# A change to a kernel

A Trainium2 kernel in raw Bass. Each change is traced through the code before it is run; then its result is given, and at the end why.

## The inputs

From the reference program:

~~~python
kernel_name = 'mk_adaln_d1_jaxref_r8_61d2ea'
~~~

The reference program's inputs, by name, type and shape:

~~~text
L0_attn_x: float32 [4, 512, 128]
L0_attn_Wd_q_w: float32 [128, 64]
L0_attn_Wd_q_b: float32 [64]
L0_attn_Wu_q_w: float32 [64, 128]
L0_attn_Wu_q_b: float32 [128]
L0_attn_Wq_r_w: float32 [64, 128]
L0_attn_Wq_r_b: float32 [128]
L0_attn_Wk_r_w: float32 [128, 128]
L0_attn_Wk_r_b: float32 [128]
L0_attn_Wd_kv_w: float32 [128, 64]
L0_attn_Wd_kv_b: float32 [64]
L0_attn_Wu_k_w: float32 [64, 128]
L0_attn_Wu_k_b: float32 [128]
L0_attn_Wu_v_w: float32 [64, 128]
L0_attn_Wu_v_b: float32 [128]
L0_attn_Wo_w: float32 [128, 128]
L0_attn_Wo_b: float32 [128]
L0_ffn_Wg: float32 [128, 8]
L0_ffn_W1: float32 [8, 128, 512]
L0_ffn_b1: float32 [8, 512]
L0_ffn_W2: float32 [8, 512, 128]
L0_ffn_b2: float32 [8, 128]
L0_c: float32 [4, 128]
L0_wmod: float32 [128, 768]
~~~

## The kernel

This version passes the check below. Parts that the changes do not touch are left out, as marked.

~~~python
import numpy as np
import concourse.bass as bass
from concourse import mybir
from contextlib import ExitStack
NB, L, D = 4, 512, 128
NT = NB * L
NH, HD = 16, 8
DC = 64
TC = L // 128
NS = NB * NH // 4
NE, FF, CAP = 8, 512, 2
TOP = NT * CAP // NE
FC = FF // 128
SC = TOP // 128
SCALE = 1.0 / 12.0
EPS = 1e-5
PART_Q = [0, 0, 0, 1, 1, 2]
PART_K = [1, 0, 2, 0, 1, 0]
PR = 8 * len(PART_Q)
HW = D + NE + D
ROUNDS = 15
CHUNKS, SLOT_BANK = ((0, 2), (2, NE)), (2, 6)
M_GA, M_SB, M_CB, M_GB = range(4)
def build(nc, t, out):
    fp32, bf16, fp16, i32 = mybir.dt.float32, mybir.dt.bfloat16, mybir.dt.float16, mybir.dt.int32
    ACT = mybir.ActivationFunctionType
    ALU = mybir.AluOpType
    AX = mybir.AxisListType
    ds = bass.ds
    qs_dram = nc.dram_tensor("q_parts", [NB, len(PART_Q), 2, HD, 8, L], bf16, kind="Internal").ap()
    ks_dram = nc.dram_tensor("k_parts", [NB, len(PART_Q), 2, HD, 8, L], bf16, kind="Internal").ap()
    logit_dram = nc.dram_tensor("logits", [NE, NT], fp32, kind="Internal").ap()
    rows_dram = nc.dram_tensor("rows", [NT, HW], fp32, kind="Internal").ap()
    ctx = ExitStack()
    with ctx:
        def sb(name, shape, dt=fp32):
            return ctx.enter_context(nc.sbuf_tensor(name, shape, dt))
        def sem(name):
            return ctx.enter_context(nc.semaphore(name))
        X = sb("X", [128, NB * TC, D])
# ... lines 41 to 45 left out
        bv_row = sb("bv_row", [128, D])
        bo_row = sb("bo_row", [128, D])
        cos_t = sb("cos_t", [D, L])
        sin_t = sb("sin_t", [D, L])
        wo = sb("wo", [D, D])
        wg = sb("wg", [D, NE])
        ident = sb("ident", [128, 128])
        se = sb("se", [D, 4, NB])
        modcol = sb("modcol", [D, 2, NB])
        modrow = sb("modrow", [128, NB, 4 * D])
        wo_g = sb("wo_g", [D, NB, D])
        bo_g = sb("bo_g", [128, NB, D])
        stat = sb("stat", [128, NB * TC, 6])
# ... lines 59 to 62 left out
        Vall = sb("Vall", [128, NB, 4, TC, 32])
        MQ, EK = (sb(n, [128, 2, 2, L], bf16) for n in ("MQ", "EK"))
        MK, EQ = (sb(n, [128, 2, 2, 2, L], bf16) for n in ("MK", "EQ"))
# ... lines 66 to 69 left out
        PT = big[:, :].rearrange("p (u j c q) -> p u j c q", u=2, j=4, c=TC)
        VA = sb("VA", [128, 2, TC, 4, 32])
# ... lines 72 to 74 left out
        def carve():
            at = [0]
            def view(*shape, dt=fp32):
                n = int(np.prod(shape)) * (4 if dt in (fp32, i32) else 2) // 4
                v = big[:, at[0]:at[0] + n]
                at[0] += n
                assert at[0] <= 2 * 4 * TC * L
                v = v if dt == fp32 else v.bitcast(dt)
                names = "abcd"[:len(shape)]
                return v.rearrange(f"p ({' '.join(names)}) -> p {' '.join(names)}", **dict(zip(names, shape)))
            return view
        view = carve()
# ... lines 87 to 90 left out
        kp, qp = view(2, 3, L, dt=bf16), view(2, 3, L, dt=bf16)
        def flat(buf, letters):
            axes = " ".join(letters)
            return buf[:].rearrange(f"p {axes} -> p ({axes})")
        x2 = X
        aT = flat(MQ, "abt").bitcast(fp32).rearrange("p (u t) -> p u t", t=L)
        mk_place = flat(MK, "abct").bitcast(fp32)
        xn2 = mk_place[:, 0:2 * L].rearrange("p (u c d) -> p u c d", u=2, c=TC)
        h2T = mk_place[:, 2 * L:4 * L].rearrange("p (u t) -> p u t", t=L)
        lgs = flat(Vall, "abcd")
        rw = sb("rw", [128, NB * TC, D + NE])
        rw_place = flat(rw, "ab")
        sgn, mag = (rw_place[:, i * 2 * NB * D:(i + 1) * 2 * NB * D].rearrange("p (b j d) -> p b j d", b=NB, j=2)
                    for i in range(2))
        ge = sb("ge", [128, NB * TC * NE])
        stat2, mv2 = sb("stat2", [128, NB * TC, 6]), sb("mv2", [128, NB * TC, 2])
        var2, rstd2 = sb("var2", [128, NB * TC]), sb("rstd2", [128, NB * TC])
        view = carve()
        NSEG = 128 // NE
        lg = view(128)
        sv, junk, gt, eq, ep, sel, pp = (view(128) for _ in range(7))
        cnt3, cnt_gt = (view(4, dt=fp16)[:, 0:w] for w in (3, 1))
        reach3, ge3 = view(3), view(3, 128)
        reached, lim, lim1 = (view(1) for _ in range(3))
        cand3, base, found = view(3, dt=i32), view(1, dt=i32), view(1, dt=i32)
        posi, posa, posb = (view(128, dt=i32) for _ in range(3))
# ... lines 117 to 122 left out
        view = carve()
# ... lines 124 to 130 left out
        ps = ctx.enter_context(nc.psum_tensor("ps", [128, 8, 512], fp32))
        l_x = [sem(f"l_x{b}") for b in range(NB)]
        l_id, l_w, l_tab, l_c = sem("l_id"), sem("l_w"), sem("l_tab"), sem("l_c")
# ... lines 134 to 151 left out
        s_sc, s_ex, s_va, s_pv, s_oe, s_ot, s_rs, s_no = (
            sem(n) for n in ("s_sc", "s_ex", "s_va", "s_pv", "s_oe", "s_ot", "s_rs", "s_no"))
        s_prep, s_gp, s_xb = sem("s_prep"), sem("s_gp"), sem("s_xb")
        s_aT, s_aTe, s_y, s_x2 = (sem(n) for n in ("s_aT", "s_aTe", "s_y", "s_x2"))
        s_st2, s_v2, s_r2, s_xn2, s_xm2, s_h2 = (
            sem(n) for n in ("s_st2", "s_v2", "s_r2", "s_xn2", "s_xm2", "s_h2"))
        s_h2t, s_h2e, s_lg, s_lge, s_gl, s_ge, s_g1, s_g = (
            sem(n) for n in ("s_h2t", "s_h2e", "s_lg", "s_lge", "s_gl", "s_ge", "s_g1", "s_g"))
        w_out, w_row = sem("w_out"), sem("w_row")
        w_gb = sem("w_gb")
        l_top, l_lg = sem("l_top"), sem("l_lg")
        s_cnt, s_tot, s_cand, s_sig, s_sel, s_selp, s_tk = (
            sem(n) for n in ("s_cnt", "s_tot", "s_cand", "s_sig", "s_sel", "s_selp", "s_tk"))
        s_one_ab, s_slot, s_idx, s_ones = sem("s_one_ab"), sem("s_slot"), sem("s_idx"), sem("s_ones")
        l_w1 = [sem(f"l_w1_{u}") for u in range(2)]
        l_w2 = [sem(f"l_w2_{u}") for u in range(2)]
        g_in = [sem(f"g_in{u}") for u in range(2)]
# ... lines 169 to 173 left out
        def _(sp):
# ... lines 175 to 177 left out
            for b in range(NB):
                sp.dma_start(X[:, b * TC:(b + 1) * TC, :],
                             t["x"][b].rearrange("(c p) d -> p c d", p=128)).then_inc(l_x[b], 16)
                if b < 3:
                    dst, src = ((w_x, "w_x"), (bcol, "bcol"), (w_ct, "w_ct"))[b]
                    sp.dma_start(dst[:], t[src]).then_inc(l_w, 16)
            sp.dma_start(cos_t[:], t["cos"]).then_inc(l_tab, 16)
            sp.dma_start(sin_t[:], t["sin"]).then_inc(l_tab, 16)
            sp.dma_start(bv_row[:], t["brow"][0:1, :].to_broadcast([128, D])).then_inc(l_tab, 16)
            sp.dma_start(bo_row[:], t["brow"][1:2, :].to_broadcast([128, D])).then_inc(l_tab, 16)
            sp.dma_start(wo[:], t["wo"]).then_inc(l_tab, 16)
            sp.dma_start(wg[:], t["wg"]).then_inc(l_tab, 16)
            for dst, src in ((b1c, "b1c"), (same_e, "same_e"), (lower, "lower"), (scale_t, "scale_t"), (cand_t, "cand_t"),
                             (iota32, "iota32"), (tok16, "tok16")):
                sp.dma_start(dst[:], t[src]).then_inc(l_top, 16)
            sp.dma_start(b2r[:], t["b2"].unsqueeze(0).to_broadcast([128, NE, D])).then_inc(l_top, 16)
            def store_parts(b, u):
                for buf, dram, order, done, w in ((kp, ks_dram, PART_K, s_kl, w_k),
                                                  (qp, qs_dram, PART_Q, s_ql, w_q)):
                    sp.wait_ge(done, b + 1)
                    places = dram[b].rearrange("j a d h t -> (a d h) j t")
                    for p in range(3):
                        at = [j for j in range(len(order)) if order[j] == p]
                        step = at[1] - at[0] if len(at) > 1 else 1
                        sp.dma_start(
                            places[:, at[0]:at[-1] + 1:step, :],
                            buf[:, u, p, :].unsqueeze(1).to_broadcast([128, len(at), L])).then_inc(w[u], 16)
            def load_group(s, kbuf, qbuf, slot, done):
                for buf, part in ((kbuf, ks_dram), (qbuf, qs_dram)):
                    for half in range(2):
                        if isinstance(s, int):
                            src = part[s // 4:s // 4 + 1, :, half, :, 2 * (s % 4):2 * (s % 4) + 2, :]
                        else:
                            src = part[ds(s // 4, 1), :, half, :, ds((s % 4) * 2, 2), :]
                        rows = slice(64 * half, 64 * half + PR)
                        sp.dma_start(buf[rows, slot, half] if buf in (MK, EQ) else buf[rows, slot],
                                     src.rearrange("o j d i t -> (o j) d (i t)")).then_inc(done, 16)
            def load_max(s, slot):
                sp.wait_ge(s_parts, s + 1)
                for half in range(2):
                    for p in range(3):
                        r = 64 * half + PR + p
                        sp.dma_start(EQ[r:r + 1, slot, half].rearrange("p i q -> p (i q)"),
                                     mxp[8 * half:8 * half + 8, slot, p, :]).then_inc(l_e[slot], 16)
            def step(s, u, more_max=True, more=True):
                if more_max:
                    sp.wait_ge(s_mx, 8 * (s + 2))
                    load_group(s + 3, MK, MQ, 1 - u, l_m[1 - u])
                if more:
                    if not (isinstance(s, int) and s == 0):
                        sp.wait_ge(s_sc, 16 * s)
                    load_group(s + 1, EK, EQ, 1 - u, l_e[1 - u])
                    load_max(s + 1, 1 - u)
# ... lines 231 to 257 left out
                    rows_dram[b * L:(b + 1) * L, D + NE:HW].rearrange("(c p) d -> p c d", p=128),
                    modrow[:, b:b + 1, M_GB * D:(M_GB + 1) * D].to_broadcast([128, TC, D])).then_inc(w_gb, 16)
            for b in range(NB):
                sp.wait_ge(s_x2, b + 1)
                sp.dma_start(out[b].rearrange("(c p) d -> p c d", p=128),
                             x2[:, b * TC:(b + 1) * TC, :]).then_inc(w_out, 16)
            sp.wait_ge(s_lge, NB)
            sp.dma_start(lg, lgs[0:NE, :]).then_inc(l_lg, 16)
            sp.wait_ge(s_g, 1)
            sp.dma_start(rows_dram[:, 0:D + NE].rearrange("(n p) d -> p n d", p=128), rw[:]).then_inc(w_row, 16)
            def load_expert(e, u):
                if isinstance(e, int):
                    a, b = t["w1"][e], t["w2"][e]
                else:
                    a = t["w1"][ds(e, 1)].rearrange("o h f -> (o h) f")
                    b = t["w2"][ds(e, 1)].rearrange("o f h -> (o f) h")
                    sp.wait_ge(s_up, (e - 1) * FC)
                sp.dma_start(w1s[:, u, :], a).then_inc(l_w1[u], 16)
                if not isinstance(e, int):
                    sp.wait_ge(s_dn, e - 1)
                sp.dma_start(w2s[:, u, :, :], b.rearrange("(c p) h -> p c h", p=128)).then_inc(l_w2[u], 16)
# ... lines 279 to 284 left out
        def _(pool):
            for s_ in (s_kt, s_qt, s_kf, s_u, s_qad, s_qf):
                pool.sem_inc(s_, 1)
            for s_ in (*w_k, *w_q):
                pool.sem_inc(s_, 16)
            nc.gpsimd.memset(mhalf[:], -0.5).then_inc(s_const, 1)
            pool.wait_ge(s_const, 1)
            for b in range(NB):
                t4 = slice(b * TC, (b + 1) * TC)
                pool.wait_ge(s_ln, b + 1)
                nc.gpsimd.tensor_tensor(rstd[:, t4], var[:, t4], mhalf[:, t4], ALU.pow).then_inc(s_rstd, 1)
            nc.gpsimd.memset(EK[:], 1.0).then_inc(s_one, 1)
            for buf in (MQ, MK, EQ):
                nc.gpsimd.memset(buf[:], 0.0).then_inc(s_one, 1)
            nc.gpsimd.memset(VA[:], 0.0).then_inc(s_prep, 1)
            pool.wait_ge(s_prep, 1)
            nc.gpsimd.memset(VA[:, :, :, :, HD:HD + 1], 1.0).then_inc(s_prep, 1)
            nc.gpsimd.memset(ones[:], 1.0).then_inc(s_ones, 1)
            with pool.Fori(0, NB // 2) as it:
                for u in range(2):
                    b = it * 2 + u
                    pool.wait_ge(s_qt, b + 2)
                    nc.gpsimd.tensor_tensor(qad[:], qcs[:], qss[:], ALU.add).then_inc(s_qad, 1)
                    pool.wait_ge(s_qad, b + 2)
                    pool.wait_ge(s_u, b + 2)
                    nc.gpsimd.tensor_tensor(qf[:], qad[:], qu[:], ALU.add).then_inc(s_qf, 1)
                    pool.wait_ge(s_qf, b + 2)
                    pool.wait_ge(s_qh, b + 1)
                    nc.gpsimd.tensor_tensor(qr[:], qf[:], qp[:, u, 0, :], ALU.subtract).then_inc(s_qr, 1)
                    pool.wait_ge(s_qm, b + 1)
                    nc.gpsimd.tensor_tensor(qp[:, u, 2, :], qr[:], qp[:, u, 1, :], ALU.subtract).then_inc(s_ql, 1)
            pool.wait_ge(s_prep, 2)
            def values(s, u):
                if not (isinstance(s, int) and s < 2):
                    pool.wait_ge(s_pv, s - 1)
                pool.sem_inc(s_held, 1)
                src = (Vall[:, s // 4, s % 4] if isinstance(s, int)
                       else Vall[:, ds(s // 4, 1), ds(s % 4, 1)].rearrange("p a b c d -> p (a b c) d"))
                nc.gpsimd.tensor_copy(VA[:, u, :, :, 0:HD],
                                      src.rearrange("p c (j d) -> p c j d", d=HD)).then_inc(s_va, 1)
            def max_parts(s, u):
                if not (isinstance(s, int) and s < 2):
                    pool.wait_ge(l_e[u], (s // 2) * 160)
                pool.wait_ge(s_mn, s + 1)
                pool.sem_inc(s_held, 1)
                nc.gpsimd.tensor_copy(mxp[:, u, 0, :], mxn[:]).then_inc(s_pp, 1)
                pool.wait_ge(s_pp, 3 * s + 1)
                nc.gpsimd.tensor_tensor(mxr[:], mxn[:], mxp[:, u, 0, :], ALU.subtract).then_inc(s_pp, 1)
                pool.wait_ge(s_pp, 3 * s + 2)
                pool.sem_inc(s_held, 1)
                nc.gpsimd.tensor_copy(mxp[:, u, 1, :], mxr[:]).then_inc(s_pp, 1)
                pool.wait_ge(s_pp, 3 * s + 3)
                nc.gpsimd.tensor_tensor(mxp[:, u, 2, :], mxr[:], mxp[:, u, 1, :],
# ... lines 338 to 354 left out
            def rstd_2(b):
                t4 = slice(b * TC, (b + 1) * TC)
                pool.wait_ge(s_v2, b + 1)
                nc.gpsimd.tensor_tensor(rstd2[:, t4], var2[:, t4], mhalf[:, 0:TC], ALU.pow).then_inc(s_r2, 1)
            def shift_2(b):
                pool.wait_ge(s_xm2, b + 1)
                nc.gpsimd.tensor_tensor(rw[:, b * TC:(b + 1) * TC, 0:D], xn2[:, b % 2],
                                        modrow[:, b:b + 1, M_SB * D:(M_SB + 1) * D].to_broadcast([128, TC, D]),
                                        ALU.add).then_inc(s_h2, 1)
# ... lines 364 to 372 left out
            def gather(e):
                if e >= 2:
                    pool.wait_ge(s_gg, e - 1)
                for c in range(SC):
                    pool.indirect_dma_start(
                        out=ex[:, e % 2, c, :], out_offset=None, in_=rows_dram,
                        in_offset=bass.IndirectOffsetOnAxis(ap=idx[:, e, c:c + 1], axis=0)).then_inc(g_in[e % 2], 16)
            def scatter(e):
                pool.wait_ge(s_yo, e + 1)
                if e > 0:
                    pool.wait_ge(w_sc[(e - 1) % 2], (e - 1) // 2 * 64 + 64)
                for c in range(SC):
                    pool.indirect_dma_start(
                        out=out_rows, out_offset=bass.IndirectOffsetOnAxis(ap=idx[:, e, c:c + 1], axis=0),
                        in_=ys[:, e % 2, c, :], in_offset=None, compute_op=ALU.add).then_inc(w_sc[e % 2], 16)
# ... lines 388 to 400 left out
        def _(act):
            act.wait_ge(l_c, 32)
            nc.scalar.activation(se[:, 0, :], cT[:], ACT.Exp, scale=-1.0).then_inc(s_silu, 1)
            def modrow_out(b):
                act.wait_ge(s_mod, b + 2)
                nc.scalar.activation(modrow[:, b, :], ps[:, 2 + b % 2, :], ACT.Copy).then_inc(s_modr, 1)
# ... lines 407 to 409 left out
            def h_out(b):
                act.wait_ge(s_T, b + 1)
                nc.scalar.activation(hT[:, b, :], ps[:, 6 + b % 2, :], ACT.Identity,
                                     bias=modcol[:, 0, b:b + 1], scale=modcol[:, 1, b:b + 1]).then_inc(s_hT, 1)
            def ct_out(b):
                act.wait_ge(s_CT, b + 1)
                nc.scalar.activation(ct[:, b, :], ps[:, b % 2, :], ACT.Identity, bias=bcol[:, 0:1]).then_inc(s_ct, 1)
            h_out(0)
            act.wait_ge(l_w, 48)
            for b in range(1, NB):
                h_out(b)
# ... lines 421 to 424 left out
            with act.Fori(0, NB // 2) as it:
                for u in range(2):
                    b = it * 2 + u
                    act.wait_ge(s_kf, b + 2)
                    act.wait_ge(w_k[u], it * 48 + 16)
                    nc.scalar.activation(kp[:, u, 0, :], kf[:], ACT.Copy).then_inc(s_kh, 1)
                    act.wait_ge(s_kr, b + 1)
                    nc.scalar.activation(kp[:, u, 1, :], kr[:], ACT.Copy).then_inc(s_km, 1)
                    act.wait_ge(s_qc, b + 1)
                    act.wait_ge(s_qf, b + 1)
                    nc.scalar.activation(qu[:], ps[:, 4, :], ACT.Identity, bias=bcol[:, 1:2]).then_inc(s_u, 1)
                    act.wait_ge(s_qf, b + 2)
                    act.wait_ge(w_q[u], it * 48 + 16)
                    nc.scalar.activation(qp[:, u, 0, :], qf[:], ACT.Copy).then_inc(s_qh, 1)
                    act.wait_ge(s_qr, b + 1)
                    nc.scalar.activation(qp[:, u, 1, :], qr[:], ACT.Copy).then_inc(s_qm, 1)
            def max_out(s):
                act.wait_ge(s_mt, s + 1)
                if not (isinstance(s, int) and s == 0):
                    act.wait_ge(s_parts, s)
                nc.scalar.activation(mxn[:], ps[0:16, 7, 0:128], ACT.Copy).then_inc(s_mn, 1)
            def out_copy(s):
                act.wait_ge(s_pv, s + 1)
                if not (isinstance(s, int) and s == 0):
                    act.wait_ge(s_ot, s)
                nc.scalar.activation(osb[:], ps[:, 6, :], ACT.Copy).then_inc(s_oe, 1)
            def gates_out(b):
                act.wait_ge(s_gl, b + 1)
                cols = slice(b * TC * NE, (b + 1) * TC * NE)
                nc.scalar.activation(ge[:, cols], ps[:, 1, cols], ACT.Exp, scale=-1.0).then_inc(s_ge, 1)
            def step(s, u, prev=True, more_max=True, gates=False):
                for n in range(16):
                    if n == 1 and prev:
                        out_copy(s - 2)
                    if n == 4 and more_max:
                        max_out(s + 1)
                    if n in (9, 14) and gates:
                        gates_out(0 if n == 9 else 1)
                    i, kc, half = n // 8, (n // 2) % 4, n % 2
                    if n == 0 and not (isinstance(s, int) and s < 2):
                        act.wait_ge(s_pv, s - 1)
                    act.wait_ge(s_sc, 16 * s + n + 1)
                    nc.scalar.activation(PT[:, u, 2 * i + half, kc, :], ps[:, 4 + half, :], ACT.Exp,
                                         scale=SCALE).then_inc(s_ex, 1)
            max_out(0)
            max_out(1)
            step(0, 0, prev=False, more_max=False)
            step(1, 1, prev=False)
            with act.Fori(1, NS // 2 - 1) as it:
                step(it * 2, 0)
                step(it * 2 + 1, 1)
            step(14, 0)
            step(15, 1, more_max=False, gates=True)
            out_copy(14)
            out_copy(15)
            gates_out(2)
            gates_out(3)
            act.wait_ge(l_lg, 16)
            nc.scalar.activation(sv, lg, ACT.Exp, scale=-1.0).then_inc(s_sig, 1)
            for n, (first, last) in enumerate(CHUNKS):
                act.wait_ge(s_slot, 3 * n + 1)
                cols = slice(first * 32, last * 32)
                nc.scalar.activation(slots[0:16, cols], ps[0:16, SLOT_BANK[n], cols], ACT.Copy).then_inc(s_slot, 1)
            act.wait_ge(l_top, 16 * 8)
            def gelu(e, u):
                if not (isinstance(e, int) and e < 2):
                    act.wait_ge(s_dn, e - 1)
                for f in range(FC):
                    act.wait_ge(s_up, e * FC + f + 1)
                    bias = b1c[:, e, f:f + 1] if isinstance(e, int) else b1c[:, ds(e, 1), f]
                    nc.scalar.activation(hid[:, u, f, :], ps[:, 1 + f, :], ACT.Gelu, bias=bias).then_inc(s_gelu, 1)
# ... lines 496 to 501 left out
        def _(dve):
            dve.wait_ge(s_silu, 1)
            nc.vector.tensor_scalar_add(se[:, 1, :], se[:, 0, :], 1.0).then_inc(s_silu, 1)
            dve.wait_ge(s_silu, 2)
            nc.vector.reciprocal(se[:, 2, :], se[:, 1, :]).then_inc(s_silu, 1)
            dve.wait_ge(s_silu, 3)
            nc.vector.tensor_tensor(se[:, 3, :], se[:, 2, :], cT[:], ALU.mult).then_inc(s_silu, 1)
            def moments(b):
                t4 = slice(b * TC, (b + 1) * TC)
                dve.wait_ge(l_x[b], 16)
                for n in range(b * TC, (b + 1) * TC):
                    ins = nc.vector.bn_stats(stat[:, n, :], X[:, n, :])
                ins.then_inc(s_stat, 1)
                dve.wait_ge(s_stat, 2 * b + 1)
                for n in range(b * TC, (b + 1) * TC):
                    ins = nc.vector.bn_aggr(mv[:, n, :], stat[:, n, :])
                ins.then_inc(s_stat, 1)
                dve.wait_ge(s_stat, 2 * b + 2)
                nc.vector.tensor_scalar_add(var[:, t4], mv[:, t4, 1], EPS).then_inc(s_ln, 1)
            def norm(b):
                dve.wait_ge(s_rstd, b + 1)
                for n in range(b * TC, (b + 1) * TC):
                    ins = nc.vector.tensor_scalar(xn[:, n, :], X[:, n, :], mv[:, n, 0:1], rstd[:, n:n + 1],
                                                  ALU.subtract, ALU.mult)
                ins.then_inc(s_xn, 1)
# ... lines 527 to 553 left out
            def values_out(b):
                dve.wait_ge(s_V, b + 1)
                nc.vector.tensor_tensor(
                    Vall[:, b], ps[:, 4 + b % 2, :].rearrange("p (c g d) -> p g c d", c=TC, g=4),
                    bv_row[:].rearrange("p (g d) -> p g d", g=4).unsqueeze(2).to_broadcast([128, 4, TC, 32]),
                    ALU.add).then_inc(s_vd, 1)
# ... lines 560 to 589 left out
            def normed(s):
                dve.wait_ge(s_ot, s + 1)
                o = ps[:, 7, :].rearrange("p (a d) -> p a d", d=32)
                nc.vector.reciprocal(rs[:].unsqueeze(2), o[:, :, HD:HD + 1]).then_inc(s_rs, 1)
                dve.wait_ge(s_rs, s + 1)
                dst = (An[:, s // 4, :, s % 4, :] if isinstance(s, int) else
                       An[:, ds(s // 4, 1), :, ds(s % 4, 1), :].rearrange("p a q g c -> p (a q g) c"))
                nc.vector.tensor_tensor(
                    dst.rearrange("p q (j d) -> p q j d", d=HD),
                    o.rearrange("p (q j) d -> p q j d", j=4)[:, :, :, 0:HD],
                    rs[:].rearrange("p (q j) -> p q j", j=4).unsqueeze(3).to_broadcast([128, TC, 4, HD]),
                    ALU.mult).then_inc(s_no, 1)
            def maxima(s, u, n):
                if n == 0 and not (isinstance(s, int) and s < 2):
                    dve.wait_ge(s_mt, s - 1)
                dve.wait_ge(s_mx, 8 * s + n + 1)
                nc.vector.tensor_reduce(mx[:, u, :].rearrange("p (h a) -> p h a", h=2)[:, :, n],
                                        ps[:, 2 * (n % 2):2 * (n % 2) + 2, :], AX.X, ALU.max,
                                        negate=True).then_inc(s_mxd, 1)
            def step(s, u, prev=True, more_max=True):
                for n in range(8):
                    if more_max:
                        maxima(s + 2, u, n)
                    if n == 5 and prev:
                        normed(s - 2)
            def residual(b):
                t4 = range(b * TC, (b + 1) * TC)
                rows = slice(b * TC, (b + 1) * TC)
                dve.wait_ge(s_y, b + 1)
                nc.vector.tensor_tensor(x2[:, rows], ps[:, 1, :].rearrange("p (c d) -> p c d", c=TC),
                                        X[:, rows, :], ALU.add).then_inc(s_x2, 1)
                dve.wait_ge(s_x2, b + 1)
                for n in t4:
                    ins = nc.vector.bn_stats(stat2[:, n, :], x2[:, n, :])
                ins.then_inc(s_st2, 1)
                dve.wait_ge(s_st2, b * 2 + 1)
                for n in t4:
                    ins = nc.vector.bn_aggr(mv2[:, n, :], stat2[:, n, :])
                ins.then_inc(s_st2, 1)
                dve.wait_ge(s_st2, b * 2 + 2)
                nc.vector.tensor_scalar_add(var2[:, rows], mv2[:, rows, 1], EPS).then_inc(s_v2, 1)
            def normed_2(b):
                dve.wait_ge(s_r2, b + 1)
                if b >= 2:
                    dve.wait_ge(s_h2, b - 1)
                for c in range(TC):
                    n = b * TC + c
                    ins = nc.vector.tensor_scalar(xn2[:, b % 2, c, :], x2[:, n, :], mv2[:, n, 0:1], rstd2[:, n:n + 1],
                                                  ALU.subtract, ALU.mult)
                ins.then_inc(s_xn2, 1)
                dve.wait_ge(s_xn2, b + 1)
                nc.vector.tensor_tensor(xn2[:, b % 2], xn2[:, b % 2],
                                        modrow[:, b:b + 1, M_CB * D:(M_CB + 1) * D].to_broadcast([128, TC, D]),
                                        ALU.mult).then_inc(s_xm2, 1)
                if b == NB - 1:
                    dve.wait_ge(s_xm2, b + 1)
                    dve.wait_ge(s_h2, b)
                    nc.vector.tensor_tensor(rw[:, b * TC:(b + 1) * TC, 0:D], xn2[:, b % 2],
                                            modrow[:, b:b + 1, M_SB * D:(M_SB + 1) * D].to_broadcast([128, TC, D]),
                                            ALU.add).then_inc(s_h2, 1)
            def a_out(b):
                dve.wait_ge(s_aT, b + 1)
                if b >= 2:
                    dve.wait_ge(s_y, b - 1)
                nc.vector.tensor_copy(aT[:, b % 2, :], ps[:, 0, :]).then_inc(s_aTe, 1)
            def h2_out(b):
                dve.wait_ge(s_h2t, b + 1)
                if b >= 2:
                    dve.wait_ge(s_gl, b - 1)
                nc.vector.tensor_copy(h2T[:, b % 2, :], ps[:, 2, :]).then_inc(s_h2e, 1)
            def logits_out(b):
                dve.wait_ge(s_lg, b + 1)
                nc.vector.tensor_copy(lgs[0:NE, b * L:(b + 1) * L], ps[0:NE, 3, :]).then_inc(s_lge, 1)
            for n in range(8):
                maxima(0, 0, n)
            for n in range(8):
                maxima(1, 1, n)
            step(0, 0, prev=False)
            step(1, 1, prev=False)
# ... lines 669 to 676 left out
            a_out(2)
            normed_2(0)
            normed(12)
            residual(2)
            normed_2(1)
            h2_out(0)
            dve.wait_ge(s_va, NS)
            logits_out(0)
            normed_2(2)
            h2_out(1)
            normed(13)
            logits_out(1)
            h2_out(2)
            normed(14)
            logits_out(2)
            normed(15)
            a_out(3)
            residual(3)
            normed_2(3)
            h2_out(3)
            logits_out(3)
            dve.wait_ge(s_ge, NB)
            nc.vector.tensor_scalar_add(ge[:], ge[:], 1.0).then_inc(s_g1, 1)
            dve.wait_ge(s_g1, 1)
            nc.vector.reciprocal(rw[:, :, D:D + NE], ge[:].rearrange("p (n e) -> p n e", e=NE)).then_inc(s_g, 1)
            dve.wait_ge(s_sig, 1)
            nc.vector.tensor_scalar_add(junk, sv, 1.0).then_inc(s_sig, 1)
            dve.wait_ge(l_top, 16 * 8)
            dve.wait_ge(s_sig, 2)
            nc.vector.reciprocal(sv, junk)
            nc.vector.memset(base, 0)
            nc.vector.tensor_copy(cand3, cand_t[:, 0, :]).then_inc(s_sig, 1)
            dve.wait_ge(s_sig, 3)
            with dve.Fori(0, ROUNDS // 5) as it:
                for v in range(5):
                    k = it * 5 + v
                    for j in range(3):
                        ins = nc.vector.tensor_scalar(ge3[:, j, :], sv, cand3[:, j:j + 1].bitcast(fp32), None, ALU.is_ge,
                                                      ALU.add, accum_out=cnt3[:, j:j + 1])
# ... lines 716 to 728 left out
            def link(ins):
                step_[0] += 1
                ins.then_inc(s_tk, 1)
                dve.wait_ge(s_tk, step_[0])
# ... lines 733 to 751 left out
            def rows_up(e, u):
                dve.wait_ge(s_gt, e + 1)
                nc.vector.tensor_copy(exT[:, u, :], ps[:, 0, :]).then_inc(s_gx, 1)
            def factors(e, u):
                if not (isinstance(e, int) and e < 2):
                    dve.wait_ge(s_yo, e - 1)
                g = ex[:, u, :, D + e:D + e + 1] if isinstance(e, int) else ex[:, u, :, ds(e + D, 1)]
                nc.vector.tensor_tensor(gg[:, u], ex[:, u, :, D + NE:HW], g.to_broadcast([128, SC, D]),
                                        ALU.mult).then_inc(s_gg, 1)
# ... lines 761 to 782 left out
            def gated(e, u):
                dve.wait_ge(s_dn, e + 1)
                b2v = b2r[:, e:e + 1, :] if isinstance(e, int) else b2r[:, ds(e, 1), :]
                nc.vector.tensor_tensor(yb[:, u], ps[:, 5 + u, :].rearrange("p (c d) -> p c d", c=SC),
                                        b2v.to_broadcast([128, SC, D]), ALU.add).then_inc(s_yb, 1)
                dve.wait_ge(s_yb, e + 1)
                dve.wait_ge(s_gg, e + 1)
                if not (isinstance(e, int) and e < 2):
                    dve.wait_ge(w_sc[u], (e // 2) * 64)
                nc.vector.tensor_tensor(ys[:, u], yb[:, u], gg[:, u], ALU.mult).then_inc(s_yo, 1)
# ... lines 793 to 803 left out
        def _(pe):
# ... lines 805 to 809 left out
            def modrows(b):
                if b >= 2:
                    pe.wait_ge(s_modr, b - 1)
                mm(ps[:, 2 + b % 2, :], se[:, 3, b:b + 1].to_broadcast([D, 128]), wmod[:, 2 * D:6 * D],
                   start=True, stop=True).then_inc(s_mod, 1)
# ... lines 815 to 848 left out
            with pe.Fori(0, NB) as b:
# ... lines 850 to 852 left out
                mm(ps[:, 2, :], w_x[:, D:2 * D], h_b, start=True, stop=True)
                mm(ps[:, 3, :], w_x[:, 2 * D:3 * D], h_b, start=True, stop=True).then_inc(s_kAB, 1)
                pe.wait_ge(s_vd, NB)
                pe.wait_ge(s_kf, b + 1)
                mm(ps[:, 5, :], w_ct[:, 3 * D:4 * D], c_b, start=True, stop=True).then_inc(s_kc, 1)
                pe.wait_ge(s_qt, b + 1)
                mm(ps[:, 6, :], w_ct[:, D:2 * D], c_b, start=True, stop=True)
                mm(ps[:, 7, :], w_ct[:, 2 * D:3 * D], c_b, start=True, stop=True).then_inc(s_qAB, 1)
                pe.wait_ge(s_u, b + 1)
                mm(ps[:, 4, :], w_ct[:, 0:D], c_b, start=True, stop=True).then_inc(s_qc, 1)
            def max_unit(s, u, n):
                i, qc = n // 4, n % 4
                if n == 0:
                    pe.wait_ge(l_m[u], (s // 2 + 1) * 64)
                if not (isinstance(s, int) and 8 * s + n < 2):
                    pe.wait_ge(s_mxd, 8 * s + n - 1)
                for half in range(2):
                    ins = mm(ps[:, 2 * (n % 2) + half, :], MQ[:, u, i, qc * 128:(qc + 1) * 128], MK[:, u, half, i, :],
                             start=True, stop=True)
                ins.then_inc(s_mx, 1)
            def max_turn(s, u):
                pe.wait_ge(s_mxd, 8 * s + 8)
                if not (isinstance(s, int) and s < 4):
                    pe.wait_ge(s_no, s - 3)
                if not (isinstance(s, int) and s == 0):
                    pe.wait_ge(s_mn, s)
                nc.tensor.transpose(ps[0:16, 7, 0:128], mx[:, u, :], ident[:]).then_inc(s_mt, 1)
            def exp_unit(s, u, n):
                i, kc, half = n // 8, (n // 2) % 4, n % 2
                if n == 0:
                    pe.wait_ge(l_e[u], (s // 2 + 1) * 160)
                if not (isinstance(s, int) and 16 * s + n < 2):
                    pe.wait_ge(s_ex, 16 * s + n - 1)
                mm(ps[:, 4 + half, :], EK[:, u, i, kc * 128:(kc + 1) * 128], EQ[:, u, half, i, :],
                   start=True, stop=True).then_inc(s_sc, 1)
            def weigh(s, u, kc):
                if kc == 0:
                    pe.wait_ge(s_ex, 16 * s + 16)
                    pe.wait_ge(s_va, s + 1)
                    if not (isinstance(s, int) and s == 0):
                        pe.wait_ge(s_oe, s)
                for j in range(4):
                    ins = mm(ps[32 * j:32 * j + 32, 6, :], VA[:, u, kc, j, :], PT[:, u, j, kc, :],
                             start=kc == 0, stop=kc == TC - 1)
                if kc == TC - 1:
                    ins.then_inc(s_pv, 1)
            def out_turn(s):
                pe.wait_ge(s_oe, s + 1)
                pe.wait_ge(s_mn, s + 4 if not isinstance(s, int) else min(s + 4, NS))
                if not (isinstance(s, int) and s == 0):
                    pe.wait_ge(s_no, s)
                for c in range(TC):
                    ins = nc.tensor.transpose(ps[:, 7, c * 128:(c + 1) * 128], osb[:, c * 128:(c + 1) * 128], ident[:])
                ins.then_inc(s_ot, 1)
            def turn_a(b):
                pe.wait_ge(s_no, 4 * b + 4)
                if b >= 1:
                    pe.wait_ge(s_aTe, b)
                for c in range(TC):
                    ins = nc.tensor.transpose(ps[:, 0, c * 128:(c + 1) * 128],
                                              An[:, b, c].rearrange("p g d -> p (g d)"), ident[:])
                ins.then_inc(s_aT, 1)
            def project(b):
                pe.wait_ge(s_aTe, b + 1)
                if b >= 1:
                    pe.wait_ge(s_x2, b)
                if b == NB - 1:
                    pe.wait_ge(s_ge, b)
                for c in range(TC):
                    ins = mm(ps[:, 1, c * 128:(c + 1) * 128], aT[:, b % 2, c * 128:(c + 1) * 128],
                             wo_g[:, b, :], start=True, stop=True)
                ins.then_inc(s_y, 1)
            def turn_h(b):
                pe.wait_ge(s_h2, b + 1)
                if b >= 1:
                    pe.wait_ge(s_h2e, b)
                for c in range(TC):
                    ins = nc.tensor.transpose(ps[:, 2, c * 128:(c + 1) * 128], rw[:, b * TC + c, 0:D], ident[:])
                ins.then_inc(s_h2t, 1)
            def route(b):
                pe.wait_ge(s_h2e, b + 1)
                if b >= 1:
                    pe.wait_ge(s_lge, b)
                pe.wait_ge(s_x2, max(b, NB - 2) + 1)
                mm(ps[0:NE, 3, :], wg[:], h2T[:, b % 2, :], start=True, stop=True).then_inc(s_lg, 1)
                for c in range(TC):
                    n = b * TC + c
                    ins = mm(ps[:, 1, n * NE:(n + 1) * NE], h2T[:, b % 2, c * 128:(c + 1) * 128], wg[:],
                             start=True, stop=True)
                ins.then_inc(s_gl, 1)
            def beside_14(n):
                for at, stage, b in ((0, turn_a, 0), (1, project, 0), (2, turn_a, 1), (4, project, 1),
                                     (5, turn_a, 2), (7, project, 2)):
                    if n == at:
                        stage(b)
            def beside_15(n):
                for at, stage, b in ((0, turn_h, 0), (2, route, 0), (3, turn_h, 1), (5, route, 1), (7, turn_h, 2)):
                    if n == at:
                        stage(b)
            def step(s, u, prev=True, prev2=True, more_max=True, turn=True, beside=None):
                for n in range(8):
                    if n == 1 and turn:
                        max_turn(s + 1, 1 - u)
                    if n == 4 and prev2:
                        out_turn(s - 2)
                    if more_max:
                        max_unit(s + 2, u, n)
                    exp_unit(s, u, 2 * n)
                    if n % 2 and prev:
                        weigh(s - 1, 1 - u, n // 2)
                    exp_unit(s, u, 2 * n + 1)
                    if beside is not None:
                        beside(n)
# ... lines 966 to 975 left out
            step(1, 1, prev2=False)
            with pe.Fori(1, NS // 2 - 1) as it:
                step(it * 2, 0)
                step(it * 2 + 1, 1)
            pe.wait_ge(s_mxd, 8 * NS)
            pe.wait_ge(s_gate, 2)
            step(14, 0, more_max=False, beside=beside_14)
            step(15, 1, more_max=False, turn=False, beside=beside_15)
            for kc in range(TC):
                weigh(15, 1, kc)
            out_turn(14)
            route(2)
            out_turn(15)
            turn_a(3)
            project(3)
            turn_h(3)
            route(3)
            pe.wait_ge(l_top, 16 * 8)
            with pe.Fori(0, ROUNDS // 5) as it:
                for v in range(5):
                    pe.wait_ge(s_cnt, it * 5 + v + 1)
                    mm(ps[:, 0, 0:3], same_e[:], cnt3, start=True, stop=True).then_inc(s_tot, 1)
            pe.wait_ge(s_sel, 1)
            mm(ps[:, 0, 0:1], same_e[:], cnt_gt, start=True, stop=True)
            mm(ps[:, 0, 1:2], lower[:], ep[:, 127:128], start=True, stop=True).then_inc(s_selp, 1)
            pe.wait_ge(s_sel, 2)
            mm(ps[:, 0, 2:3], lower[:], pp[:, 127:128], start=True, stop=True).then_inc(s_selp, 1)
            pe.wait_ge(s_sel, 3)
            nc.tensor.transpose(ps[:, 1, 0:128], junk, ident[:]).then_inc(s_selp, 1)
            def turn(e, u):
                pe.wait_ge(g_in[u], (e // 2 + 1) * 64)
                if not (isinstance(e, int) and e == 0):
                    pe.wait_ge(s_gx, e)
                for c in range(SC):
                    ins = nc.tensor.transpose(ps[:, 0, c * 128:(c + 1) * 128], ex[:, u, c, 0:D], ident[:])
                ins.then_inc(s_gt, 1)
# ... lines 1012 to 1024 left out
            def up(e, u, chunks):
                if 0 in chunks:
                    pe.wait_ge(s_gx, e + 1)
                    pe.wait_ge(l_w1[u], (e // 2 + 1) * 16)
                for f in chunks:
                    if not (isinstance(e, int) and e == 0):
                        pe.wait_ge(s_gelu, (e - 1) * FC + f + 1)
                    mm(ps[:, 1 + f, :], w1s[:, u, f * 128:(f + 1) * 128], exT[:, u, :],
                       start=True, stop=True).then_inc(s_up, 1)
            def down(e, u):
                pe.wait_ge(s_gelu, e * FC + FC)
                pe.wait_ge(l_w2[u], (e // 2 + 1) * 16)
                if not (isinstance(e, int) and e < 2):
                    pe.wait_ge(s_yb, e - 1)
                for c in range(SC):
                    for f in range(FC):
                        ins = mm(ps[:, 5 + u, c * 128:(c + 1) * 128], hid[:, u, f, c * 128:(c + 1) * 128],
                                 w2s[:, u, f, :], start=f == 0, stop=f == FC - 1)
                ins.then_inc(s_dn, 1)
            def expert(e, u):
                up(e, u, range(1, FC - 1))
                turn(e + 1, 1 - u)
                up(e, u, range(FC - 1, FC))
                up(e + 1, 1 - u, range(1))
                down(e, u)
# ... lines 1050 to 1058 left out
def tables():
    ids = np.arange(D // 2, dtype=np.float32)
    theta = (np.float32(10000.0) ** (np.float32(-2.0) * ids) / np.float32(D // 2)).astype(np.float32)
    r = np.arange(L, dtype=np.float32)[None, :] * theta[:, None]
    cos, sin = np.repeat(np.cos(r), 2, 0), np.repeat(np.sin(r), 2, 0)
    sin[0::2] *= -1.0
    return cos.astype(np.float32), sin.astype(np.float32)
def kernel(**inputs):
# ... lines 1067 to 1077 left out
    arrays = {
# ... lines 1079 to 1096 left out
        "scale_t": np.tile(2.0 ** (2 * np.arange(ROUNDS - 1, -1, -1)), (128, 1)).astype(np.float32),
        "cand_t": np.tile(np.append(np.arange(1, 4) * 4 ** np.arange(ROUNDS - 1, -1, -1)[:, None], [[0, 0, 0]], 0),
                          (128, 1, 1)).astype(np.int32),
        "iota32": np.tile(np.arange(32), (128, 1)).astype(np.float16),
# ... lines 1101 to 1104 left out
    t = {k: nc.dram_tensor("in_" + k, list(v.shape), mybir.dt.from_np(v.dtype), kind="ExternalInput").ap()
         for k, v in arrays.items()}
    out = nc.dram_tensor("out", [NB, L, D], mybir.dt.float32, kind="ExternalOutput").ap()
# ... lines 1108 to 1111 left out
~~~

## The check

Each version is built for the chip and then run in the instruction-level simulator with its race detector on. The run must end, and the outputs must be finite and agree with the reference within bounds. A version can fail by a data race, a semaphore race, a deadlock, NaN or inf, wrong values, a read of memory that it has not written, or a refusal by the build. The simulator fills memory that was never written with NaN and refuses most reads of bytes that still belong to an earlier tile. The race detector takes semaphore waits and drains, with what follows from them, as order. Queue order serves between TensorE's matmuls and transposes, except in the row-tile case below; on another engine it does not order a compute instruction's write after an earlier compute instruction's read, whatever the distance. It also counts as data races, when nothing orders them, two engines on one PSUM bank and 32-partition quadrant, reads included; two matmuls from different row tiles of one tiling mode into one bank and quadrant; and two Pool instructions in which different Q7 cores both read or both write the same 16 partitions, the cores being counted from each operand's start partition. A wait on an engine's compute instruction covers its earlier compute instructions. Most reads of SBUF or PSUM bytes last written under another tensor's name are refused, padding included.

## Change 1, to the kernel above

~~~diff
--- before.py
+++ after.py
@@ -29,7 +29,6 @@
     ds = bass.ds
     qs_dram = nc.dram_tensor("q_parts", [NB, len(PART_Q), 2, HD, 8, L], bf16, kind="Internal").ap()
     ks_dram = nc.dram_tensor("k_parts", [NB, len(PART_Q), 2, HD, 8, L], bf16, kind="Internal").ap()
-    logit_dram = nc.dram_tensor("logits", [NE, NT], fp32, kind="Internal").ap()
     rows_dram = nc.dram_tensor("rows", [NT, HW], fp32, kind="Internal").ap()
     ctx = ExitStack()
     with ctx:
@@ -49,6 +48,7 @@
         sin_t = sb("sin_t", [D, L])
         wo = sb("wo", [D, D])
         wg = sb("wg", [D, NE])
+        wg_wide = sb("wg_wide", [D, NE, 31])
         ident = sb("ident", [128, 128])
         se = sb("se", [D, 4, NB])
         modcol = sb("modcol", [D, 2, NB])
@@ -97,7 +97,6 @@
         mk_place = flat(MK, "abct").bitcast(fp32)
         xn2 = mk_place[:, 0:2 * L].rearrange("p (u c d) -> p u c d", u=2, c=TC)
         h2T = mk_place[:, 2 * L:4 * L].rearrange("p (u t) -> p u t", t=L)
-        lgs = flat(Vall, "abcd")
         rw = sb("rw", [128, NB * TC, D + NE])
         rw_place = flat(rw, "ab")
         sgn, mag = (rw_place[:, i * 2 * NB * D:(i + 1) * 2 * NB * D].rearrange("p (b j d) -> p b j d", b=NB, j=2)
@@ -107,7 +106,6 @@
         var2, rstd2 = sb("var2", [128, NB * TC]), sb("rstd2", [128, NB * TC])
         view = carve()
         NSEG = 128 // NE
-        lg = view(128)
         sv, junk, gt, eq, ep, sel, pp = (view(128) for _ in range(7))
         cnt3, cnt_gt = (view(4, dt=fp16)[:, 0:w] for w in (3, 1))
         reach3, ge3 = view(3), view(3, 128)
@@ -159,7 +157,7 @@
             sem(n) for n in ("s_h2t", "s_h2e", "s_lg", "s_lge", "s_gl", "s_ge", "s_g1", "s_g"))
         w_out, w_row = sem("w_out"), sem("w_row")
         w_gb = sem("w_gb")
-        l_top, l_lg = sem("l_top"), sem("l_lg")
+        l_top = sem("l_top")
         s_cnt, s_tot, s_cand, s_sig, s_sel, s_selp, s_tk = (
             sem(n) for n in ("s_cnt", "s_tot", "s_cand", "s_sig", "s_sel", "s_selp", "s_tk"))
         s_one_ab, s_slot, s_idx, s_ones = sem("s_one_ab"), sem("s_slot"), sem("s_idx"), sem("s_ones")
@@ -261,9 +259,7 @@
                 sp.wait_ge(s_x2, b + 1)
                 sp.dma_start(out[b].rearrange("(c p) d -> p c d", p=128),
                              x2[:, b * TC:(b + 1) * TC, :]).then_inc(w_out, 16)
-            sp.wait_ge(s_lge, NB)
-            sp.dma_start(lg, lgs[0:NE, :]).then_inc(l_lg, 16)
-            sp.wait_ge(s_g, 1)
+            sp.wait_ge(s_g, NB)
             sp.dma_start(rows_dram[:, 0:D + NE].rearrange("(n p) d -> p n d", p=128), rw[:]).then_inc(w_row, 16)
             def load_expert(e, u):
                 if isinstance(e, int):
@@ -300,6 +296,10 @@
             pool.wait_ge(s_prep, 1)
             nc.gpsimd.memset(VA[:, :, :, :, HD:HD + 1], 1.0).then_inc(s_prep, 1)
             nc.gpsimd.memset(ones[:], 1.0).then_inc(s_ones, 1)
+            nc.gpsimd.memset(wg_wide[:], 0.0).then_inc(s_prep, 1)
+            pool.wait_ge(s_prep, 3)
+            pool.wait_ge(l_tab, 96)
+            nc.gpsimd.tensor_copy(wg_wide[:, :, 15:16], wg[:].unsqueeze(2)).then_inc(s_prep, 1)
             with pool.Fori(0, NB // 2) as it:
                 for u in range(2):
                     b = it * 2 + u
@@ -452,14 +452,16 @@
                 act.wait_ge(s_gl, b + 1)
                 cols = slice(b * TC * NE, (b + 1) * TC * NE)
                 nc.scalar.activation(ge[:, cols], ps[:, 1, cols], ACT.Exp, scale=-1.0).then_inc(s_ge, 1)
-            def step(s, u, prev=True, more_max=True, gates=False):
+            def step(s, u, prev=True, more_max=True, last=False):
                 for n in range(16):
                     if n == 1 and prev:
                         out_copy(s - 2)
                     if n == 4 and more_max:
                         max_out(s + 1)
-                    if n in (9, 14) and gates:
-                        gates_out(0 if n == 9 else 1)
+                    if n == 9 and last:
+                        out_copy(14)
+                    if n in (11, 14) and last:
+                        gates_out(0 if n == 11 else 1)
                     i, kc, half = n // 8, (n // 2) % 4, n % 2
                     if n == 0 and not (isinstance(s, int) and s < 2):
                         act.wait_ge(s_pv, s - 1)
@@ -474,13 +476,12 @@
                 step(it * 2, 0)
                 step(it * 2 + 1, 1)
             step(14, 0)
-            step(15, 1, more_max=False, gates=True)
-            out_copy(14)
+            step(15, 1, more_max=False, last=True)
             out_copy(15)
             gates_out(2)
+            act.wait_ge(s_lg, 1)
+            nc.scalar.activation(sv, ps[:, 3, 0:128], ACT.Exp, scale=-1.0).then_inc(s_sig, 1)
             gates_out(3)
-            act.wait_ge(l_lg, 16)
-            nc.scalar.activation(sv, lg, ACT.Exp, scale=-1.0).then_inc(s_sig, 1)
             for n, (first, last) in enumerate(CHUNKS):
                 act.wait_ge(s_slot, 3 * n + 1)
                 cols = slice(first * 32, last * 32)
@@ -657,9 +658,13 @@
                 if b >= 2:
                     dve.wait_ge(s_gl, b - 1)
                 nc.vector.tensor_copy(h2T[:, b % 2, :], ps[:, 2, :]).then_inc(s_h2e, 1)
-            def logits_out(b):
-                dve.wait_ge(s_lg, b + 1)
-                nc.vector.tensor_copy(lgs[0:NE, b * L:(b + 1) * L], ps[0:NE, 3, :]).then_inc(s_lge, 1)
+            def gates_in(b):
+                cols = slice(b * TC * NE, (b + 1) * TC * NE)
+                dve.wait_ge(s_ge, b + 1)
+                nc.vector.tensor_scalar_add(ge[:, cols], ge[:, cols], 1.0).then_inc(s_g1, 1)
+                dve.wait_ge(s_g1, b + 1)
+                nc.vector.reciprocal(rw[:, b * TC:(b + 1) * TC, D:D + NE],
+                                     ge[:, cols].rearrange("p (n e) -> p n e", e=NE)).then_inc(s_g, 1)
             for n in range(8):
                 maxima(0, 0, n)
             for n in range(8):
@@ -680,25 +685,19 @@
             residual(2)
             normed_2(1)
             h2_out(0)
-            dve.wait_ge(s_va, NS)
-            logits_out(0)
             normed_2(2)
             h2_out(1)
             normed(13)
-            logits_out(1)
+            normed(14)
+            gates_in(0)
             h2_out(2)
-            normed(14)
-            logits_out(2)
+            gates_in(1)
             normed(15)
             a_out(3)
             residual(3)
             normed_2(3)
+            gates_in(2)
             h2_out(3)
-            logits_out(3)
-            dve.wait_ge(s_ge, NB)
-            nc.vector.tensor_scalar_add(ge[:], ge[:], 1.0).then_inc(s_g1, 1)
-            dve.wait_ge(s_g1, 1)
-            nc.vector.reciprocal(rw[:, :, D:D + NE], ge[:].rearrange("p (n e) -> p n e", e=NE)).then_inc(s_g, 1)
             dve.wait_ge(s_sig, 1)
             nc.vector.tensor_scalar_add(junk, sv, 1.0).then_inc(s_sig, 1)
             dve.wait_ge(l_top, 16 * 8)
@@ -706,6 +705,7 @@
             nc.vector.reciprocal(sv, junk)
             nc.vector.memset(base, 0)
             nc.vector.tensor_copy(cand3, cand_t[:, 0, :]).then_inc(s_sig, 1)
+            gates_in(3)
             dve.wait_ge(s_sig, 3)
             with dve.Fori(0, ROUNDS // 5) as it:
                 for v in range(5):
@@ -886,8 +886,11 @@
                 mm(ps[:, 4 + half, :], EK[:, u, i, kc * 128:(kc + 1) * 128], EQ[:, u, half, i, :],
                    start=True, stop=True).then_inc(s_sc, 1)
             def weigh(s, u, kc):
+                if isinstance(s, int):
+                    pe.wait_ge(s_ex, 16 * s + 2 * kc + 10)
+                elif kc == 0:
+                    pe.wait_ge(s_ex, 16 * s + 16)
                 if kc == 0:
-                    pe.wait_ge(s_ex, 16 * s + 16)
                     pe.wait_ge(s_va, s + 1)
                     if not (isinstance(s, int) and s == 0):
                         pe.wait_ge(s_oe, s)
@@ -931,10 +934,13 @@
                 ins.then_inc(s_h2t, 1)
             def route(b):
                 pe.wait_ge(s_h2e, b + 1)
-                if b >= 1:
-                    pe.wait_ge(s_lge, b)
                 pe.wait_ge(s_x2, max(b, NB - 2) + 1)
-                mm(ps[0:NE, 3, :], wg[:], h2T[:, b % 2, :], start=True, stop=True).then_inc(s_lg, 1)
+                for c in range(TC):
+                    n = b * TC + c
+                    ins = mm(ps[:, 3, 0:128], wg_wide[:, :, 15 - n:31 - n], h2T[:, b % 2, c * 128:(c + 1) * 128],
+                             start=n == 0, stop=n == NB * TC - 1)
+                if b == NB - 1:
+                    ins.then_inc(s_lg, 1)
                 for c in range(TC):
                     n = b * TC + c
                     ins = mm(ps[:, 1, n * NE:(n + 1) * NE], h2T[:, b % 2, c * 128:(c + 1) * 128], wg[:],
@@ -943,10 +949,6 @@
             def beside_14(n):
                 for at, stage, b in ((0, turn_a, 0), (1, project, 0), (2, turn_a, 1), (4, project, 1),
                                      (5, turn_a, 2), (7, project, 2)):
-                    if n == at:
-                        stage(b)
-            def beside_15(n):
-                for at, stage, b in ((0, turn_h, 0), (2, route, 0), (3, turn_h, 1), (5, route, 1), (7, turn_h, 2)):
                     if n == at:
                         stage(b)
             def step(s, u, prev=True, prev2=True, more_max=True, turn=True, beside=None):
@@ -979,11 +981,24 @@
                 step(it * 2 + 1, 1)
             pe.wait_ge(s_mxd, 8 * NS)
             pe.wait_ge(s_gate, 2)
+            pe.wait_ge(s_prep, 4)
             step(14, 0, more_max=False, beside=beside_14)
-            step(15, 1, more_max=False, turn=False, beside=beside_15)
-            for kc in range(TC):
-                weigh(15, 1, kc)
-            out_turn(14)
+            for n in range(8):
+                if n == 4:
+                    out_turn(13)
+                exp_unit(15, 1, 2 * n)
+                exp_unit(15, 1, 2 * n + 1)
+                if n < TC:
+                    weigh(14, 0, n)
+                elif n > TC:
+                    weigh(15, 1, n - TC - 1)
+                if n in (0, 3, 7):
+                    turn_h(n // 3)
+                elif n in (2, 5):
+                    route(n // 3)
+                elif n == 6:
+                    out_turn(14)
+            weigh(15, 1, TC - 1)
             route(2)
             out_turn(15)
             turn_a(3)
~~~

### Trace

1. The diff, in order.
 - `logit_dram`, `lgs`, `lg` and `l_lg` go; `wg_wide` [128, 8, 31] fp32 is added (992 bytes per partition). The carve over `big` now starts with `sv`.
 - SP: one DMA and its wait on `s_lge` go; the `rw` store waits `s_g >= NB`.
 - Pool: memset of `wg_wide`, waits `s_prep >= 3` and `l_tab >= 96`, copy into column 15.
 - ACT: step 15 runs `out_copy(14)` at n=9 and `gates_out` at n=11 and 14 (before: 9 and 14). `sv` is read straight from bank 3 after `s_lg >= 1`.
 - DVE: `logits_out` and the single gate block become `gates_in(b)`; `s_g1` and `s_g` now count to 4.
 - PE: `weigh` waits per `kc`; `route` accumulates in bank 3, columns 0:128; step 15 is written out by hand.

2. `wg_wide`. Who writes it before PE reads it? The memset raises `s_prep` to 3 (VA's two memsets give 1 and 2), Pool waits 3, the copy gives 4, and PE has `pe.wait_ge(s_prep, 4)` before step 14. `l_tab` receives six printed DMAs, so 96 is the full count, and `wg` is landed. Pool's later wait for 2 stays satisfied.

3. Is the new matmul shape right? `wg_wide[:, :, 15 - n:31 - n]` is 8 by 16 = 128 columns. At n=0 the slice is 15:31 and the weight sits at place 0; at n=7 it is 8:24, place 7; at n=15 it is 0:16, place 15. So token block n of expert e lands on partition 16e+n, the layout the old DMA of [8, 2048] into [128, 128] gave. The other columns add zero.
 Accumulation: `start` only at n=0, 16 matmuls over four `route` calls in bank 3. No other printed matmul targets bank 3 between them; max units there ended before `pe.wait_ge(s_mxd, 8 * NS)`. The Trainium skill says the first matmul's flag clears the bits of the whole bank over the written quadrants, and later ones add; bank 1's own starts are in a different bank. This closes.

4. `weigh` with partial waits. It reads `PT[:, u, j, kc]` for j=0..3. The last of these is written at ACT n = 8+2kc+1, which raises `s_ex` to 16s+2kc+10. That matches the wait. At kc=3 it is 16s+16.

5. Does hand-written step 15 deadlock? PE n=0: `weigh(14,0,0)` needs `s_oe >= 14`, from `out_copy(13)` at ACT n=1, which needs `s_pv` 14 and `s_ot` 13, both from step 14. PE n=4: `out_turn(13)` needs `s_oe` 14, `s_mn` 16, `s_no` 13; all are available. ACT n=9: `out_copy(14)` needs `s_pv` 15 (PE n=3) and `s_ot` 14 (PE n=4). PE n=5: `weigh(15,1,0)` needs `s_ex` 250, `s_va` 16, `s_oe` 15. PE n=6: `out_turn(14)` needs `s_no` 14, from DVE `normed(13)`, which follows `h2_out(1)`, fed by `turn_h(1)` at n=3. DVE `gates_in(0)` needs ACT n=11, and `h2_out(2)` needs `turn_h(2)` at PE n=7. No cycle appears. Pool's order is partly left out; the old DVE wait on `s_va` NS stood before `normed_2(2)`, so `values(15)` could not depend on that.

6. Bank 6: `weigh(15,1,0)` overwrites what `out_copy(14)` reads; `pe.wait_ge(s_oe, s)` with s=15 orders it. Bank 7: `out_turn(14)` waits `s_no >= 14`.

7. Bank 1. `route(b)` writes `ps[:, 1, n*8:(n+1)*8]` on all partitions; `gates_out(b)` reads `ps[:, 1, cols]`. The columns differ between b's, but the bank and quadrants are the same. `gates_out(0)` waits `s_gl >= 1`, so it follows `route(0)`. What makes `route(1)` wait for that ACT read?
 Before the change: `gates_out(0)` ran ahead of exp n=9 on ACT. PE's `exp_unit(15, 1, 11)` waits `s_ex >= 240+11-1 = 250`, meaning exp n=9 complete, and `route(1)` followed it at n=5. ACT's earlier read was covered.
 After: `gates_out(0)` runs when n=11, after exp n=10 and before exp n=11. Of the `s_ex` counts, only 252 or more covers it. PE up to `route(1)`, at n=5, has waited on:
 - `exp_unit` 10: 249; `exp_unit` 11: 250;
 - `weigh(15,1,0)`: 240+0+10 = 250, and `s_oe >= 15`, raised by `out_copy(14)` at ACT n=9, earlier than the read;
 - `s_va >= 16`, from Pool `values(15)`, whose printed wait is `s_pv >= 14`;
 - in `route(1)`: `s_h2e >= 2` and `s_x2 >= 3`.

8. Could `s_h2e >= 2` carry the order indirectly? It is raised by DVE `h2_out(1)`, which waits `s_h2t >= 2`. DVE's wait on ACT's gates is `gates_in(0)`, placed after `normed(14)`, well behind `h2_out(1)`. `normed_2(2)` before it waits on Pool's `s_r2` and `s_h2`, neither of which follows `gates_out(0)` in the printed lines. In the opposite direction, `gates_out(0)` waits only `s_gl >= 1`; exp n=10 before it needs `s_sc` 251, from `exp_unit` 10, issued before `route(1)`. So neither side waits for the other.
 The first PE wait that covers the read is 252: `exp_unit(15,1,13)` at n=6, one pass too late. The Trainium skill says ScalarE reading and TensorE writing one bank and quadrant collide even at disjoint columns.

9. The remaining gate reads. `gates_out(1)` before exp n=14: `route(2)` follows `weigh(15,1,3)`, which waits 256; ordered. `gates_out(2)`: `project(3)` waits `s_ge >= 3`, and `route(3)` follows it. `gates_out(3)` follows `s_gl >= 4`, with no later printed `route`.

10. `sv`, at the start of `big`: written after `s_lg`, raised in `route(3)` after every `weigh`. Bank 3 is read after its last accumulation. The DVE `gates_in` pairs wait `s_g1 >= b+1` between add and reciprocal. `rw` is stored after `s_g >= 4`, and `normed_2(3)` on DVE waited `s_h2 >= 3`, covering Pool's columns.

11. Weighing: shapes, counts, wg_wide and liveness close. One fault stands: ACT's `gates_out(0)` read of bank 1 against PE's `route(1)` writes, caused by moving it from n=9 to n=11 while PE's wait stays at 250. It is unordered on every schedule, whatever the timing, and the detector judges by waits. The forecast is a data race on a PSUM bank.

Verdict before the run: it fails with a data race (chance of passing: 6 in 100).

### Result

The version was refused by the build.

~~~text
AssertionError: matmul: the stationary operand (lhsT) lowers to [[248, 128], [31, 8], [1, 16]], which must be a [K, M] pattern with exactly one free dimension (got 3 dims including the partition dim); slice or rearrange lhsT so its free dims merge (the compiler back end: "RHS AP can only have one free dimension")
  line 1123, in kernel: build(nc, t, out)
  line 803, in build: @block.tensor
  line 998, in _: route(n // 3)
  line 940, in route: ins = mm(ps[:, 3, 0:128], wg_wide[:, :, 15 - n:31 - n], h2T[:, b % 2, c * 128:(c + 1) * 128],
~~~

## Trying a fix

The build refuses `route`'s accumulating matmul. In [[248, 128], [31, 8], [1, 16]] the first pair is the partition dim; `wg_wide[:, :, 15 - n:31 - n]` then takes 16 of each expert's 31 columns, so steps 31 and 1 cannot merge. The change's `[D, NE, 31]` declaration and this slice set it off. The repair needs one 128-column run. Columns 16 apart suffice: with weights at 16e+15 of 144 columns, window 15-n to 143-n puts expert e at 16e+n and zeros elsewhere. Hence declaration, copy and slice change together. The refusal also hid step 7's fault: `route(1)` is covered only to `s_ex` 250, while `gates_out(0)` now precedes exp n=11, count 252. A wait on `s_ge` in `route` supplies that order and keeps the change's placement.

~~~diff
--- before.py
+++ after.py
@@ -49,5 +49,5 @@
         wo = sb("wo", [D, D])
         wg = sb("wg", [D, NE])
-        wg_wide = sb("wg_wide", [D, NE, 31])
+        wg_wide = sb("wg_wide", [D, NE + 1, 16])
         ident = sb("ident", [128, 128])
         se = sb("se", [D, 4, NB])
@@ -300,5 +300,5 @@
             pool.wait_ge(s_prep, 3)
             pool.wait_ge(l_tab, 96)
-            nc.gpsimd.tensor_copy(wg_wide[:, :, 15:16], wg[:].unsqueeze(2)).then_inc(s_prep, 1)
+            nc.gpsimd.tensor_copy(wg_wide[:, 0:NE, 15:16], wg[:].unsqueeze(2)).then_inc(s_prep, 1)
             with pool.Fori(0, NB // 2) as it:
                 for u in range(2):
@@ -936,7 +936,9 @@
                 pe.wait_ge(s_h2e, b + 1)
                 pe.wait_ge(s_x2, max(b, NB - 2) + 1)
+                if b >= 1:
+                    pe.wait_ge(s_ge, b)
                 for c in range(TC):
                     n = b * TC + c
-                    ins = mm(ps[:, 3, 0:128], wg_wide[:, :, 15 - n:31 - n], h2T[:, b % 2, c * 128:(c + 1) * 128],
+                    ins = mm(ps[:, 3, 0:128], flat(wg_wide, "ab")[:, 15 - n:143 - n], h2T[:, b % 2, c * 128:(c + 1) * 128],
                              start=n == 0, stop=n == NB * TC - 1)
                 if b == NB - 1:
~~~

The flattened window has one free dim, stays within columns 0 to 142 and keeps the row order 16e+n; `wg_wide` shrinks from 992 to 576 bytes per partition. The `s_ge` wait cannot close a cycle: `gates_out(0)` needs `route(0)` and exp n=10, whose matmul PE issues before `route(1)`. Remaining risk is a fault the refusal hid, above all in Pool's left-out order or the reuse of `rw` by the earlier gate writes. A pass is likely. Chance of passing: 82 in 100.

The patched version passed the check.

The run confirms that the patched operand builds and that its values and order hold in the simulator; the patched version was not run on a chip. The patch cures the refusal. The `s_ge` wait was not run alone, so step 7's race is not proven by a run. Standing above the bank 3 matmuls, it also holds those back; above the bank 1 loop would do. At b = 2 and 3 earlier waits already gave that order.

## Why change 1 failed

The deciding rule comes from the build's message: the pattern of a stationary operand must lower to exactly one free dimension, whatever its column count. Before the change `route` used the whole of `wg[:]`, [D, NE], as its stationary operand, and that has one free dimension.

On a chip. The build refuses this version, so no program exists and nothing reaches a chip.

The trace in hindsight. Step 3 went wrong. It asked "Is the new matmul shape right?" and counted "8 by 16 = 128 columns". The element count and the landing partition 16e+n were right, but the pattern's legality as a stationary operand was not asked. Step 11 carries the error on when it says that shapes close and that one fault stands. Setting the declared 31 beside the slice width of 16 would have shown that the dimensions cannot merge. The printed code already hints at the form: `An[:, b, c].rearrange("p g d -> p (g d)")` flattens its operand for TensorE.

The race in steps 7 and 8 is a likely second fault that no run showed, because the build stopped first. Its counts hold: 250 is what `route(1)` has waited for, and 252 is what would cover the read. The patched version orders the two with `pe.wait_ge(s_ge, b)`. Build legality had to be settled before any ordering fault could be ranked first.

To carry over. When a change slices a multi-dimensional buffer as a matmul's stationary operand, write out its [step, count] pairs and check that the free dimensions merge into one; a correct column count is not enough.
